# Transformer layer with two causal attention branches and a top-2 expert block

A Trainium2 kernel in raw Bass, and a series of changes to it. Each change is traced through the code, then its result is given.

At build time Python generators record instructions into one `Queue` per engine, and `play` later emits each list in that order. Each recorded instruction with `inc=True` raises its engine's semaphore by 1, a DMA raises its stream's by 16, and the resulting tokens, kept in `T` and `free`, are the waits of later instructions. Iteration b of the main loop records the score maxima of batch b + 1 (`max_unit`), the Exp and PV work of batch b (`exp_unit`, `pv_unit`), and starts `prep(b + 2)`. `step()` resumes every pending generator once, so `prep`, `finish_max`, `norm`, `tail` and `moe` interleave with the main units while sharing the three `MISC` PSUM banks through the first-in first-out list `misc_free`. A lookup with `T.get` gives a wait only if the other generator has already recorded its token, so the order of recording matters.

## The kernel

This version passes the check below.

~~~python
from contextlib import ExitStack
import numpy as np
import concourse.bass as bass
from concourse import mybir
F32 = mybir.dt.float32
F32R = mybir.dt.float32r
BF16 = mybir.dt.bfloat16
ALU = mybir.AluOpType
ACT = mybir.ActivationFunctionType
AX = mybir.AxisListType
H = 16
D = 128
S = 256
EPS = 1e-5
BIG = -1e30
class Queue:
    def __init__(self, name, sem):
        self.name, self.sem, self.count, self.items, self.seen = name, sem, 0, [], {}
    def wait(self, tokens):
        for t in tokens:
            if t is None:
                continue
            sem, value = t
            if self.seen.get(id(sem), 0) < value:
                self.seen[id(sem)] = value
                self.items.append(lambda e, sem=sem, value=value: e.wait_ge(sem, value))
    def run(self, f, *tokens, inc=True):
        self.wait(tokens)
        if not inc:
            self.items.append(f)
            return None
        self.count += 1
        self.items.append(lambda e, f=f, s=self.sem: f(e).then_inc(s, 1))
        return (self.sem, self.count)
    def play(self, e):
        for f in self.items:
            f(e)
def build(nc, I, out, NB):
    ctx = ExitStack()
    with ctx:
        def sb(name, shape, dt=F32):
            return ctx.enter_context(nc.sbuf_tensor(name, shape, dt))
        def sem(name):
            return ctx.enter_context(nc.semaphore(name))
        pe, dve, act, pool = (Queue(n, sem("s_" + n)) for n in ("pe", "dve", "act", "pool"))
        sp = Queue("sp", None)
        class Stream:
            def __init__(self, name):
                self.sem, self.count = sem("d_" + name), 0
            def start(self, dst, src, *tokens):
                sp.wait(tokens)
                self.count += 16
                sp.items.append(lambda e, s=self.sem: e.dma_start(dst, src).then_inc(s, 16))
                return (self.sem, self.count)
        psum = [ctx.enter_context(nc.psum_tensor(f"ps{i}", [128, 512], F32)) for i in range(8)]
        MX, EX, PV, MISC = psum[0:2], psum[2:4], psum[4], psum[5:8]
        xs = sb("xs", [128, 16, 128])
        qsA = [sb(f"qsA{i}", [98, H, S], BF16) for i in range(2)]
        ksA = [sb(f"ksA{i}", [98, H, S], BF16) for i in range(2)]
        qsB = [sb(f"qsB{i}", [98, H, S], F32R) for i in range(2)]
        ks1 = [sb(f"ks1{i}", [98, S], F32R) for i in range(2)]
        ks2 = [sb(f"ks2{i}", [98, S], F32R) for i in range(2)]
        vA = [sb(f"vA{i}", [128, 2, H, 32]) for i in range(3)]
        vB = [sb(f"vB{i}", [128, 2, 32]) for i in range(3)]
        PT = [sb(f"PT{i}", [128, 512]) for i in range(4)]
        R0 = [sb(f"R0{i}", [128, H, 8]) for i in range(2)]
        R1 = [sb(f"R1{i}", [128, H, 4]) for i in range(2)]
        negm = [sb(f"negm{i}", [128, 32]) for i in range(2)]
        cA = sb("cA", [128, 2, 32], BF16)
        cB = sb("cB", [128, 2, 32], F32R)
        ident = sb("ident", [128, 128])
        identb = sb("identb", [128, 128], BF16)
        maskb = sb("maskb", [128, 128], BF16)
        cs4 = sb("cs4", [128, 2, 2, S])
        kcs = sb("kcs", [96, 2, S])
        wqA = sb("wqA", [128, 128])
        wkA = sb("wkA", [128, 128])
        wvA = sb("wvA", [128, 128])
        wmA = sb("wmA", [128, 128])
        cols = sb("cols", [128, 5])
        crow = sb("crow", [128, 128])
        wqx = sb("wqx", [128, 768])
        wkk = sb("wkk", [128, 208])
        wvo = sb("wvo", [128, 2, 128])
        gw = sb("gw", [128, 8])
        gb = sb("gb", [128, 8])
        pri = sb("pri", [128, 8])
        wgs = sb("wgs", [128, 576])
        wus = sb("wus", [128, 576])
        wds = sb("wds", [128, 5, 128])
        self_ = sb("self_", [16, 4, 128])
        selr = sb("selr", [16, 4, 128], F32R)
        half = sb("half", [128, 16])
        xT = sb("xT", [128, 512])
        xn = [sb(f"xn{i}", [128, 2, 128]) for i in range(4)]
        h1 = sb("h1", [128, 2, 128])
        fA = sb("fA", [128, 2, S])
        rA = sb("rA", [128, 2, S])
        pA = sb("pA", [128, 3, 2, S], BF16)
        tc_ = sb("tc_", [128, 2, 2, S])
        ts_ = sb("ts_", [128, 2, 2, S])
        pB = sb("pB", [128, 2, 3, 2, S], F32R)
        kt_ = sb("kt_", [96, 3, S])
        OT = [sb(f"OT{i}", [128, 512]) for i in range(2)]
        rden = [sb(f"rden{i}", [128, 16]) for i in range(2)]
        AT = sb("AT", [128, 2, 128])
        BT = sb("BT", [128, 2, 256])
        aT = sb("aT", [128, 768])
        yz = sb("yz", [128, 4, 4, 128])
        yy, zz = [yz[:, i] for i in range(2)], [yz[:, 2 + i] for i in range(2)]
        x2 = sb("x2", [128, 4, 128])
        x2T = sb("x2T", [128, 512])
        hT = sb("hT", [128, 5, 512])
        th = [sb(f"th{i}", [128, 512]) for i in range(2)]
        cbs = [sb(f"cbs{i}", [128, 512]) for i in range(2)]
        st = sb("st", [128, 8, 6])
        mv = sb("mv", [128, 8, 2])
        sm = sb("sm", [128, 8, 16])
        rt = sb("rt", [128, 12, 4, 8])
        rs = sb("rs", [128, 12, 4])
        ct2 = sb("ct2", [16, 512], F32R)
        sq = dT = x2[:].rearrange("p i c -> p (i c)")
        scrA = [nc.dram_tensor(f"scrA{i}", (128, 3, 2, S), BF16).ap() for i in range(2)]
        scrB = [nc.dram_tensor(f"scrB{i}", (12, 128, S), F32).ap() for i in range(2)]
        misc_free = [(i, None) for i in range(3)]
        def take(n):
            if len(misc_free) < n:
                return None
            got = [misc_free.pop(0) for _ in range(n)]
            return [(MISC[i], i, t) for i, t in got]
        def give(i, token):
            misc_free.append((i, token))
        def mm(o, l, r, start, stop):
            return lambda e: e.matmul(o, l, r, start=start, stop=stop, skip_group_check=True)
        def bc(ap, n):
            return ap.unsqueeze(1).broadcast_to([ap.shape[0], n, ap.shape[1]])
        def bl(ap, n):
            return ap.unsqueeze(len(ap.shape)).broadcast_to([*ap.shape, n])
        dx = [Stream(f"x{i}") for i in range(4)]
        tx = {}
        T = {}
        def load_x(c):
            if 2 * c < NB:
                j = c % 4
                tx[2 * c] = tx[2 * c + 1] = dx[j].start(xs[:, 4 * j:4 * j + 4, :], I["x"][512 * c:512 * c + 512, :].rearrange("(n p) c -> p n c", p=128),
                                                        T.get(("z", 2 * c - 8)), T.get(("z", 2 * c - 7)))
        load_x(0)
        dw = Stream("w")
        raw = hT[0:32, 0:4, :].rearrange("p f t -> p (f t)").rearrange("p (h c) -> p h c", h=H)
        raw2 = sb("raw2", [32, H, 16])
        raw3 = yz[0:32].rearrange("p i t c -> p (i t) c")
        for dst, src in (
            (ident[:], I["ident"]), (cs4[:, 0], I["cs"]), (kcs[:], I["kcs"]), (fA[:, 0, 0:128], I["mask"]),
            (wqA[:], I["Wq"]), (wkA[:], I["Wk"]), (wvA[:], I["Wv"]), (wmA[:], I["Wm"]), (cols[:], I["cols"]),
            (crow[:], I["bm"].broadcast_to([128, 128])), (raw, I["WnT"]), (raw2[:], I["WkvbT"]), (raw3, I["WoN"]),
            (wqx[:, 256:768], I["Wx"]), (wkk[:], I["Wkk"]), (gw[:], I["Wgate"]),
            (gb[:], I["eb"].broadcast_to([128, 8])), (pri[:], I["pri"].broadcast_to([128, 8])), (self_[:], I["sel"]),
            (wgs[:, 0:512].rearrange("p (e i) -> p e i", e=8), I["Wg"].rearrange("e c i -> c e i")), (wgs[:, 512:576], I["sWg"][0]),
            (wus[:, 0:512].rearrange("p (e i) -> p e i", e=8), I["Wu"].rearrange("e c i -> c e i")), (wus[:, 512:576], I["sWu"][0]),
            (wds[:, 0:4, :], I["Wd"].rearrange("(t e) i c -> (e i) t c", e=2)), (wds[0:64, 4, :], I["sWd"][0]),
        ):
            tw = dw.start(dst, src)
        load_x(1)
        W = {}
        W["idb"] = dve.run(lambda e: e.tensor_copy(identb[:], ident[:]), tw)
        W["mask"] = dve.run(lambda e: e.tensor_copy(maskb[:], fA[:, 0, 0:128]), tw)
        w1, w2 = cols[:, 2:3], cols[:, 3:4]
        W["wkk"] = dve.run(lambda e: e.tensor_scalar(wkk[:], wkk[:], w1, None, ALU.mult), tw)
        W["wx"] = dve.run(lambda e: e.tensor_scalar(wqx[:, 256:768], wqx[:, 256:768], w1, None, ALU.mult), tw)
        W["gw"] = dve.run(lambda e: e.tensor_scalar(gw[:], gw[:], w2, None, ALU.mult), tw)
        W["wg"] = dve.run(lambda e: e.tensor_scalar(wgs[:], wgs[:], w2, None, ALU.mult), tw)
        W["wu"] = dve.run(lambda e: e.tensor_scalar(wus[:], wus[:], w2, None, ALU.mult), tw)
        dve.run(lambda e: e.tensor_scalar(wds[:, 0:4, :], wds[:, 0:4, :], 0.5, None, ALU.mult), tw)
        W["wd"] = dve.run(lambda e: e.tensor_scalar(wds[0:64, 4, :], wds[0:64, 4, :], 0.5, None, ALU.mult), tw)
        W["sel"] = dve.run(lambda e: e.tensor_copy(selr[:], self_[:]), tw)
        W["half"] = pool.run(lambda e: e.memset(half[:], -0.5))
        W["cs"] = Stream("cs").start(cs4[:, 1], I["sn"])
        for i in range(2):
            pool.run(lambda e, i=i: e.memset(qsA[i][:], 0.0))
            W["zq", i] = (pool.sem, pool.count)
            W["zk0", i] = dve.run(lambda e, i=i: e.memset(ksA[i][:], 0.0))
            W["zk", i] = dve.run(lambda e, i=i: e.memset(ksA[i][96:98, :, :], 1.0), W["zk0", i])
            dve.run(lambda e, i=i: e.memset(ks1[i][96:98, :].bitcast(F32), 1.0))
            W["ks", i] = dve.run(lambda e, i=i: e.memset(ks2[i][96:98, :].bitcast(F32), 0.0))
        for i in range(3):
            W["v0", i] = dve.run(lambda e, i=i: e.memset(vA[i][:], 0.0))
            W["v1", i] = dve.run(lambda e, i=i: e.memset(vB[i][:], 0.0))
            dve.run(lambda e, i=i: e.memset(vA[i][:, :, :, 8:9], 1.0), W["v0", i])
            W["v", i] = dve.run(lambda e, i=i: e.memset(vB[i][:, :, 16:17], 1.0), W["v1", i])
        (bk, bi, bt), = take(1)
        for h in range(H):
            t = pe.run(mm(bk[:, 16 * h:16 * h + 16], raw[:, h, :], raw2[:, h, :], h == 0, h == H - 1), tw)
        W["wn"] = dve.run(lambda e, bk=bk: e.tensor_scalar(wqx[:, 0:256], bk[:, 0:256], w1, None, ALU.mult), t)
        give(bi, W["wn"])
        (bk, bi, bt), = take(1)
        for h in range(H):
            t = pe.run(mm(bk[:, 16 * h:16 * h + 16], raw3[:, h, :], raw2[:, h, :], h == 0, h == H - 1), tw, bt)
        t = dve.run(lambda e, bk=bk: e.tensor_copy(aT[:, 0:256], bk[:, 0:256]), t)
        give(bi, t)
        (bk, bi, bt), = take(1)
        for a in range(2):
            t2 = pe.run(lambda e, a=a, bk=bk: e.transpose(bk[:, 128 * a:128 * a + 128], aT[:, 128 * a:128 * a + 128], ident[:]), t, tw, bt)
        W["wvo"] = dve.run(lambda e, bk=bk: e.tensor_copy(wvo[:], bk[:, 0:256].rearrange("p (a c) -> p a c", a=2)), t2)
        give(bi, W["wvo"])
        (bk, bi, bt), = take(1)
        t = dve.run(lambda e: e.tensor_copy(sq[:, 0:128], cols[:, 4:5].broadcast_to([128, 128])), tw)
        t = pe.run(mm(bk[:, 0:128], sq[:, 0:128], wmA[:], True, True), t, bt)
        W["crow"] = dve.run(lambda e, bk=bk: e.tensor_tensor(crow[:], bk[:, 0:128], crow[:], ALU.add), t)
        give(bi, W["crow"])
        def stats(b):
            c = slice(2 * (b % 8), 2 * (b % 8) + 2)
            w = T.get(("mvfree", b - 4))
            o = 2 * (b % 4)
            for i in range(2):
                t = dve.run(lambda e, i=i: e.bn_stats(st[:, o + i, :], xs[:, 2 * (b % 8) + i, :]), tx[b], w)
                t = dve.run(lambda e, i=i: e.bn_aggr(mv[:, o + i, :], st[:, o + i, :]), t)
            t0 = dve.run(lambda e: e.tensor_scalar(sm[:, 0, c], mv[:, o:o + 2, 1], EPS, None, ALU.add), t)
            t6 = dve.run(lambda e: e.tensor_copy(sm[:, 6, c], mv[:, o:o + 2, 0]), t)
            t1 = pool.run(lambda e: e.tensor_tensor(sm[:, 1, c], sm[:, 0, c], half[:, 0:2], ALU.pow), t0, W["half"])
            yield
            t2 = dve.run(lambda e: e.tensor_tensor(sm[:, 2, c], sm[:, 1, c], sm[:, 1, c], ALU.mult), t1)
            t3 = dve.run(lambda e: e.tensor_tensor(sm[:, 3, c], sm[:, 2, c], mv[:, o:o + 2, 1], ALU.mult), t2)
            T["mvfree", b] = t3
            t4 = dve.run(lambda e: e.tensor_scalar(sm[:, 7, c], sm[:, 3, c], EPS, None, ALU.add), t3)
            t5 = pool.run(lambda e: e.tensor_tensor(sm[:, 4, c], sm[:, 7, c], half[:, 0:2], ALU.pow), t4)
            yield
            t = dve.run(lambda e: e.tensor_tensor(sm[:, 5, c], sm[:, 1, c], sm[:, 4, c], ALU.mult), t5, t1)
            T["stats", b] = t
        dA = [(Stream(f"aw{i}"), Stream(f"ar{i}")) for i in range(2)]
        dB = [(Stream(f"bw{i}"), Stream(f"br{i}")) for i in range(2)]
        def bank(n=1):
            while True:
                got = take(n)
                if got:
                    return got
                yield
        def prep(b):
            s = sl = b % 2
            s3 = b % 3
            yield from stats(b)
            X = xn[b % 4]
            tn = []
            for i in range(2):
                j = 2 * (b % 8) + i
                tn.append(dve.run(lambda e, i=i, j=j: e.tensor_scalar(X[:, i, :], xs[:, j, :], sm[:, 6, j:j + 1], sm[:, 1, j:j + 1],
                                                          ALU.subtract, ALU.mult), T["stats", b], T.get(("xnfree", b - 4))))
                tn.append(dve.run(lambda e, i=i, j=j: e.tensor_scalar(h1[:, i, :], xs[:, j, :], sm[:, 6, j:j + 1], sm[:, 5, j:j + 1],
                                                          ALU.subtract, ALU.mult), T["stats", b], T.get(("h1free", b - 1))))
            T["xn", b] = tn[2]
            yield
            (bk, bi, bt), = yield from bank()
            for i in range(2):
                pe.run(lambda e, i=i, bk=bk: e.transpose(bk[:, 128 * i:128 * i + 128], X[:, i, :], ident[:]), bt, tn[-1], tw, inc=False)
            for i in range(2):
                t = pe.run(lambda e, i=i, bk=bk: e.transpose(bk[:, 256 + 128 * i:384 + 128 * i], h1[:, i, :], ident[:]))
            T["h1free", b] = t
            txt = act.run(lambda e, bk=bk: e.activation(xT[:], bk[:], ACT.Copy), t, T.get(("xTfree", b - 1)))
            give(bi, txt)
            yield
            xnT, h1T = xT[:, 0:256], xT[:, 256:512]
            (bk, bi, bt), = yield from bank()
            pe.run(mm(bk[:, 0:256], wqA[:], xnT, True, True), bt, tw, txt, inc=False)
            t = pe.run(mm(bk[:, 256:512], wkA[:], xnT, False, True))
            yield
            fw = T.get(("fAfree", b - 1))
            act.run(lambda e, bk=bk: e.activation(fA[:, 0, :], bk[:, 0:256], ACT.Identity, bias=cols[:, 0:1]), t, fw, W["mask"])
            tf = act.run(lambda e, bk=bk: e.activation(fA[:, 1, :], bk[:, 256:512], ACT.Identity, bias=cols[:, 1:2]))
            give(bi, tf)
            pw = T.get(("pAfree", b - 1))
            yield
            th_ = dve.run(lambda e: e.tensor_copy(pA[:, 0], fA[:]), tf, pw)
            yield
            tr = pool.run(lambda e: e.tensor_tensor(rA[:], fA[:], pA[:, 0], ALU.subtract), th_, T.get(("rAfree", b - 1)))
            T["fAfree", b] = tr
            yield
            (bk, bi, bt), = yield from bank()
            pe.run(mm(bk[:, 0:256], wqx[:, 0:128], h1T, True, True), bt, W["wn"], W["wx"], inc=False)
            t = pe.run(mm(bk[:, 256:512], wqx[:, 128:256], h1T, False, True))
            bw = T.get(("pBfree", b - 1))
            yield
            tm = dve.run(lambda e: e.tensor_copy(pA[:, 1], rA[:]), tr)
            bk3 = bk[:].rearrange("p (a t) -> p a t", a=2)
            t1 = act.run(lambda e, bk3=bk3: e.activation(pB[:, 0, 0], bk3, ACT.Copy), t, bw)
            yield
            t2 = dve.run(lambda e, bk3=bk3: e.tensor_tensor(pB[:, 1, 0], bk3, pB[:, 0, 0].bitcast(F32), ALU.subtract), t1)
            give(bi, t2)
            yield
            tl = pool.run(lambda e: e.tensor_tensor(pA[:, 2], rA[:], pA[:, 1], ALU.subtract), tm)
            T["rAfree", b] = tl
            t = dA[sl][0].start(scrA[sl], pA[:], tl, T.get(("ardone", b - 2)))
            T["pAfree", b] = t
            while b >= 2 and ("expend", 0, b - 2) not in T:
                yield
            xf = T.get(("expend", 0, b - 2))
            for q, dst, order, z in ((0, qsA[s], (0, 0, 0, 1, 1, 2), W["zq", s]), (1, ksA[s], (0, 1, 2, 0, 1, 0), W["zk", s])):
                for r, part in enumerate(order):
                    t3 = dA[sl][1].start(dst[8 * r:8 * r + 8, :, :], scrA[sl][:, part, q, :].rearrange("(h d) t -> d h t", d=8), t, xf, z)
            T["ardone", b] = T["stA", b] = t3
            (bk, bi, bt), = yield from bank()
            for i in range(2):
                pe.run(mm(bk[:, 128 * i:128 * i + 128], xT[:, 128 * i:128 * i + 128], wvA[:], i == 0, True), bt, inc=False)
            for i in range(2):
                t = pe.run(mm(bk[:, 256 + 16 * i:272 + 16 * i], xT[:, 256 + 128 * i:384 + 128 * i], wkk[:, 192:208], False, True))
            yield
            act.run(lambda e, bk=bk: e.activation(vA[s3][:, :, :, 0:8], bk[:, 0:256].rearrange("p (a h d) -> p a h d", a=2, h=H), ACT.Copy), t, T.get(("pvdone", b - 3)), W["v", s3])
            t = act.run(lambda e, bk=bk: e.activation(vB[s3][:, :, 0:16], bk[:, 256:288].rearrange("p (a r) -> p a r", a=2), ACT.Copy))
            give(bi, t)
            T["v", b] = t
            yield
            trs = []
            for a in range(2):
                (bk, bi, bt), = yield from bank()
                pe.run(mm(bk[:, 0:256], wqx[:, 256 + 128 * a:384 + 128 * a], h1T, True, True), bt, inc=False)
                t = pe.run(mm(bk[:, 256:512], wqx[:, 512 + 128 * a:640 + 128 * a], h1T, False, True))
                bk3 = bk[:].rearrange("p (a t) -> p a t", a=2)
                rw = T.get(("rotfree", b - 1))
                yield
                dve.run(lambda e, a=a, bk3=bk3: e.tensor_tensor(tc_[:, a], bk3, cs4[:, 0], ALU.mult), t, rw)
                for x in range(2):
                    t2 = dve.run(lambda e, a=a, bk3=bk3, x=x: e.tensor_tensor(ts_[:, a, 1 - x], bk3[:, x, :], cs4[:, 1, x, :], ALU.mult), W["cs"], rw)
                give(bi, t2)
                trs.append(pool.run(lambda e, a=a: e.tensor_tensor(tc_[:, a], tc_[:, a], ts_[:, a], ALU.add), t2))
                yield
            rot = tc_[:].rearrange("p a x t -> p x a t")
            t1 = act.run(lambda e: e.activation(pB[:, 0, 1:3], rot, ACT.Copy), trs[-1], bw)
            yield
            tb = dve.run(lambda e: e.tensor_tensor(pB[:, 1, 1:3], rot, pB[:, 0, 1:3].bitcast(F32), ALU.subtract), t1)
            T["rotfree", b] = tb
            t2 = dB[sl][0].start(scrB[sl].rearrange("x p t -> p x t"), pB[:].bitcast(F32).rearrange("p u k a t -> p (u k a) t"), tb, T.get(("brdone", b - 2)))
            T["pBfree", b] = t2
            while b >= 2 and ("expend", 1, b - 2) not in T:
                yield
            xf = T.get(("expend", 1, b - 2))
            (bk, bi, bt), = yield from bank()
            pe.run(mm(bk[0:96, 0:256], wkk[:, 0:96], h1T, True, True), bt, W["wkk"], inc=False)
            t = pe.run(mm(bk[0:96, 256:512], wkk[:, 96:192], h1T, False, True))
            T["xTfree", b] = t
            yield
            t = dve.run(lambda e, bk=bk: e.tensor_tensor(kt_[:, 0:2], bk[0:96, :].rearrange("p (a t) -> p a t", a=2), kcs[:], ALU.mult), t, tw, T.get(("ktfree", b - 1)))
            give(bi, t)
            t = dve.run(lambda e: e.tensor_tensor(kt_[:, 2], kt_[:, 0], kt_[:, 1], ALU.add), t)
            t = dve.run(lambda e: e.tensor_copy(ks1[s][0:96, :], kt_[:, 2]), t, xf, W["ks", s])
            t = dve.run(lambda e: e.tensor_tensor(ks2[s][0:96, :], kt_[:, 2], ks1[s][0:96, :].bitcast(F32), ALU.subtract), t)
            T["ktfree", b] = T["ks", b] = t
            for u in range(2):
                for kd in range(3):
                    r0 = 48 * u + 16 * kd
                    src = scrB[sl][6 * u + 2 * kd:6 * u + 2 * kd + 2].rearrange("a (h r) t -> r (a h) t", r=16)
                    t4 = dB[sl][1].start(qsB[s][r0:r0 + 16, :, :].bitcast(F32), src, t2, xf)
            T["brdone", b] = T["stB", b] = t4
            yield
        UNITS = []
        for hh in range(2):
            UNITS += [(0, 8 * hh + 2 * k, 2) for k in range(4)] + [(1, 8 * hh + 4 * k, 4) for k in range(2)]
        free = {}
        def scores(br, s, bkt, unit, K, w):
            kt, h0, n = unit
            q0, qn = 128 * kt, 256 - 128 * kt
            if br == 0:
                for i in range(n):
                    pe.run(mm(bkt[:, qn * i:qn * i + qn], ksA[s][0:K, h0 + i, 128 * kt:128 * kt + 128],
                              qsA[s][0:K, h0 + i, q0:256], i == 0, False), *w, inc=False)
            else:
                o = bkt[:].rearrange("p (h q) -> p h q", h=n)
                r = qsB[s][0:K, h0:h0 + n, q0:256]
                pe.run(mm(o, ks1[s][0:K, 128 * kt:128 * kt + 128], r, True, False), *w, inc=False)
                pe.run(mm(o, ks2[s][0:K, 128 * kt:128 * kt + 128], r, False, False), inc=False)
            o = bkt[:].rearrange("p (h q) -> p h q", h=n)[:, :, 0:128]
            return pe.run(mm(o, identb[:], bc(maskb[:], n), False, True), W["idb"], W["mask"])
        dc = [Stream(f"c{i}") for i in range(2)]
        cnt = {"mx": 0, "ex": 0, "pt": 0}
        def max_unit(br, b, u):
            unit = kt, h0, n = UNITS[u]
            i = cnt["mx"] = cnt["mx"] + 1
            bkt = MX[i % 2]
            w = [free.get(("mx", i % 2)), T["stA", b]] if br == 0 else [free.get(("mx", i % 2)), T["stB", b], T["ks", b]]
            t = scores(br, b % 2, bkt, unit, 96, w)
            red = R0[br][:, h0:h0 + 2, :] if kt == 0 else R1[br][:, h0:h0 + 4, :]
            t = dve.run(lambda e: e.tensor_reduce(red, bkt[:].rearrange("p (c q) -> p c q", q=32), AX.X, ALU.max, apply_transpose=True),
                        t, T.get(("Rfree", br, b - 1)))
            free["mx", i % 2] = t
            T["R", br, b] = t
        def finish_max(br, b):
            s = b % 2
            t = dve.run(lambda e: e.tensor_tensor(R0[br][:, :, 4:8], R0[br][:, :, 4:8], R1[br][:], ALU.max), T["R", br, b])
            yield
            (bk, bi, bt), = yield from bank()
            t = pe.run(lambda e, bk=bk: e.transpose(bk[:, 0:128], R0[br][:].rearrange("p h q -> p (h q)"), ident[:]), t, bt)
            T["Rfree", br, b] = t
            yield
            cc = (cA, cB)[br]
            t = dve.run(lambda e, bk=bk: e.tensor_reduce(negm[br][:], bk[:, 0:128].rearrange("p (k q) -> p q k", k=4), AX.X, ALU.max, negate=True), t)
            give(bi, t)
            t = dve.run(lambda e: e.tensor_copy(cc[:, 0], negm[br][:]), t, T.get(("cdone", br, b - 1)))
            hi = cc[:, 0] if br == 0 else cc[:, 0].bitcast(F32)
            t = dve.run(lambda e: e.tensor_tensor(cc[:, 1], negm[br][:], hi, ALU.subtract), t)
            yield
            for r in range(2):
                dst = (qsA, qsB)[br][s][96 + r:97 + r, :, :]
                src = cc[:, r]
                if br:
                    dst, src = dst.bitcast(F32), src.bitcast(F32)
                t2 = dc[br].start(dst.rearrange("o h (b c) -> o (h b) c", c=32), src, t, T.get(("expend", br, b - 2)), W["zq", s])
            T["cdone", br, b] = t2
        def exp_unit(br, b, u):
            unit = kt, h0, n = UNITS[u]
            i = cnt["ex"] = cnt["ex"] + 1
            bkt = EX[i % 2]
            t = scores(br, b % 2, bkt, unit, 98, [free.get(("ex", i % 2)), T["cdone", br, b]])
            if u == 11:
                T["expend", br, b] = t
            p = i % 4
            t = act.run(lambda e: e.activation(PT[p][:], bkt[:], ACT.Exp, scale=(8.0 ** -0.5, 0.125)[br]), t, free.get(("pt", p)))
            free["ex", i % 2] = t
            return (br, b, u, p, t)
        def pv_unit(br, b, u, p, t):
            kt, h0, n = UNITS[u]
            s = b % 3
            q0, qn = 128 * kt, 256 - 128 * kt
            w = [t, T["v", b]]
            if u % 6 == 0:
                w.append(free.get("pv"))
            for i in range(n):
                h = h0 + i
                g, j = h // 4 % 2, h % 4
                v = vA[s][:, kt, h, :] if br == 0 else vB[s][:, kt, :]
                t = pe.run(mm(PV[32 * j:32 * j + 32, 256 * g + q0:256 * g + 256], v, PT[p][:, qn * i:qn * i + qn],
                              kt == 0 and g == 0, kt == 1), *w, inc=i == n - 1)
            free["pt", p] = t
            T["pvdone", b] = t
            if u % 6 == 5:
                hh = u // 6
                o = cnt["ot"] = cnt.get("ot", 0) + 1
                t = act.run(lambda e: e.activation(OT[o % 2][:], PV[:], ACT.Copy), t, free.get(("ot", o % 2)))
                free["pv"] = t
                gens.append(norm(br, b, hh, o % 2, t))
        def norm(br, b, hh, o, t):
            yield
            (bk, bi, bt), = yield from bank()
            for qt in range(2):
                for g in range(2):
                    c = 256 * qt + 128 * g
                    t2 = pe.run(lambda e, c=c, qt=qt, g=g, bk=bk: e.transpose(bk[:, c:c + 128], OT[o][:, 256 * g + 128 * qt:256 * g + 128 * qt + 128], ident[:]),
                                t, bt, inc=qt + g == 2)
            free["ot", o] = t2
            yield
            d = (8, 16)[br]
            v = bk[:].rearrange("p (q h r) -> p q h r", q=2, h=8)
            rd = rden[o]
            t = dve.run(lambda e: e.reciprocal(rd[:].rearrange("p (q h) -> p q h", q=2), v[:, :, :, d]), t2, free.get(("rd", o)))
            dst = (AT, BT)[br][:].rearrange("p q (h r) -> p q h r", r=d)[:, :, 8 * hh:8 * hh + 8, :]
            t = dve.run(lambda e: e.tensor_tensor(dst, v[:, :, :, 0:d], bl(rd[:].rearrange("p (q h) -> p q h", q=2), d), ALU.mult), t, T.get(("ATfree", b - 1)))
            free["rd", o] = t
            give(bi, t)
            T["norm", b] = t
            if br == 1 and hh == 1:
                gens.append(tail(b))
        def tail(b):
            p, o = b // 2, 2 * (b % 2)
            yp, zp = yy[p % 2], zz[p % 2]
            yield
            (ba, ia, ta), = yield from bank()
            for qt in range(2):
                t = pe.run(lambda e, qt=qt, ba=ba: e.transpose(ba[:, 128 * qt:128 * qt + 128], AT[:, qt, :], ident[:]), T["norm", b], ta, inc=qt == 1)
            t1 = act.run(lambda e, ba=ba: e.activation(aT[:, 0:256], ba[:, 0:256], ACT.Copy), t, T.get(("aTfree", b - 1)), W["wvo"])
            give(ia, t1)
            yield
            (ba, ia, ta), = yield from bank()
            for a in range(2):
                for qt in range(2):
                    c = 256 * a + 128 * qt
                    t = pe.run(lambda e, a=a, qt=qt, c=c, ba=ba: e.transpose(ba[:, c:c + 128], BT[:, qt, 128 * a:128 * a + 128], ident[:]), ta, inc=a + qt == 2)
            T["ATfree", b] = t
            t2 = act.run(lambda e, ba=ba: e.activation(aT[:, 256:768], ba[:], ACT.Copy), t)
            give(ia, t2)
            yield
            (ba, ia, ta), = yield from bank()
            for qt in range(2):
                pe.run(mm(ba[:, 128 * qt:128 * qt + 128], aT[:, 128 * qt:128 * qt + 128], wmA[:], qt == 0, True), t2, ta, inc=False)
            for qt in range(2):
                pe.run(mm(ba[:, 256 + 128 * qt:384 + 128 * qt], aT[:, 256 + 128 * qt:384 + 128 * qt], wvo[:, 0], False, False), inc=False)
                t = pe.run(mm(ba[:, 256 + 128 * qt:384 + 128 * qt], aT[:, 512 + 128 * qt:640 + 128 * qt], wvo[:, 1], False, True))
            T["aTfree", b] = t
            yield
            v = ba[:].rearrange("p (x t c) -> p x t c", x=2, t=2)
            ty = dve.run(lambda e: e.tensor_tensor(yp[:, o:o + 2, :], v[:, 1], xn[b % 4][:], ALU.add), t, T.get(("odone", p - 2)))
            T["xnfree", b] = ty
            tz = dve.run(lambda e: e.tensor_tensor(zp[:, o:o + 2, :], v[:, 0], xs[:, 2 * (b % 8):2 * (b % 8) + 2, :], ALU.add))
            give(ia, tz)
            tz = pool.run(lambda e: e.tensor_tensor(zp[:, o:o + 2, :], zp[:, o:o + 2, :], yp[:, o:o + 2, :], ALU.add), tz, ty)
            tz = pool.run(lambda e: e.tensor_tensor(zp[:, o:o + 2, :], zp[:, o:o + 2, :], bc(crow[:], 2), ALU.add), tz, W["crow"])
            T["z", b] = tz
            T["y", b] = ty
            if b % 2:
                gens.append(moe(p))
        dout = [Stream(f"o{i}") for i in range(2)]
        def moe(p):
            yp, zp = yy[p % 2], zz[p % 2]
            ty = T["y", 2 * p + 1]
            wm = T.get(("moedone", p - 1))
            for i in range(4):
                t = act.run(lambda e, i=i: e.activation(sq[:, 128 * i:128 * i + 128], yp[:, i, :], ACT.Square, accum_out=rs[:, 0, i:i + 1]), ty, wm, W["crow"])
            yield
            t = dve.run(lambda e: e.tensor_scalar(rs[:, 1], rs[:, 0], 1.0 / 128, EPS, ALU.mult, ALU.add), t)
            t = pool.run(lambda e: e.tensor_tensor(rs[:, 2], rs[:, 1], half[:, 0:4], ALU.pow), t)
            yield
            t = pool.run(lambda e: e.tensor_tensor(x2[:], yp, bl(rs[:, 2], 128), ALU.mult), t)
            yield
            yield
            (bk, bi, bt), = yield from bank()
            for i in range(4):
                t2 = pe.run(lambda e, i=i, bk=bk: e.transpose(bk[:, 128 * i:128 * i + 128], x2[:, i, :], ident[:]), t, bt, inc=i == 3)
            tx2 = act.run(lambda e, bk=bk: e.activation(x2T[:], bk[:], ACT.Copy), t2)
            give(bi, tx2)
            yield
            (bk, bi, bt), = yield from bank()
            for i in range(4):
                t = pe.run(mm(bk[:, 8 * i:8 * i + 8], x2T[:, 128 * i:128 * i + 128], gw[:], i == 0, True), tx2, bt, W["gw"], inc=i == 3)
            L, DD, EE, Q1, O1, D2, Q2, O2, WW = (rt[:, i] for i in range(9))
            yield
            t = dve.run(lambda e, bk=bk: e.tensor_tensor(L, bk[:, 0:32].rearrange("p (i x) -> p i x", i=4), bc(gb[:], 4), ALU.add), t, tw)
            give(bi, t)
            t = dve.run(lambda e: e.tensor_reduce(rs[:, 3], L, AX.X, ALU.max), t)
            td = dve.run(lambda e: e.tensor_tensor(DD, L, bl(rs[:, 3], 8), ALU.subtract), t)
            te = act.run(lambda e: e.activation(EE, DD, ACT.Exp), td)
            t = dve.run(lambda e: e.scalar_tensor_tensor(Q1, DD, 0.0, bc(pri[:], 4), ALU.is_ge, ALU.mult), td)
            t = dve.run(lambda e: e.tensor_reduce(rs[:, 4], Q1, AX.X, ALU.max), t)
            t = dve.run(lambda e: e.tensor_tensor(O1, Q1, bl(rs[:, 4], 8), ALU.is_equal), t)
            yield
            t = dve.run(lambda e: e.scalar_tensor_tensor(D2, O1, BIG, DD, ALU.mult, ALU.add), t)
            yield
            t = dve.run(lambda e: e.tensor_reduce(rs[:, 5], D2, AX.X, ALU.max), t)
            t = dve.run(lambda e: e.tensor_tensor(Q2, D2, bl(rs[:, 5], 8), ALU.is_ge), t)
            t = dve.run(lambda e: e.tensor_tensor(Q2, Q2, bc(pri[:], 4), ALU.mult), t)
            yield
            t = dve.run(lambda e: e.tensor_reduce(rs[:, 6], Q2, AX.X, ALU.max), t)
            t = dve.run(lambda e: e.tensor_tensor(O2, Q2, bl(rs[:, 6], 8), ALU.is_equal), t)
            t = dve.run(lambda e: e.tensor_tensor(O2, O2, O1, ALU.add), t)
            yield
            t = dve.run(lambda e: e.tensor_tensor(WW, O2, EE, ALU.mult), t, te)
            t = dve.run(lambda e: e.tensor_reduce(rs[:, 7], WW, AX.X, ALU.add), t)
            t = dve.run(lambda e: e.reciprocal(rs[:, 8], rs[:, 7]), t)
            yield
            CC = rt[:, 9:11].rearrange("p a i x -> p (a i x)").rearrange("p (i x) -> p i x", i=4)
            t = dve.run(lambda e: e.tensor_tensor(WW, WW, bl(rs[:, 8], 8), ALU.mult), t)
            hi32 = chi[:]
            t = dve.run(lambda e: e.tensor_copy(hi32, WW), t)
            t1 = dve.run(lambda e: e.tensor_copy(CC[:, :, 0:8], hi32.bitcast(F32)), t)
            t = dve.run(lambda e: e.tensor_tensor(CC[:, :, 8:16], WW, hi32.bitcast(F32), ALU.subtract), t)
            yield
            (bk, bi, bt), = yield from bank()
            for i in range(4):
                t2 = pe.run(lambda e, i=i, bk=bk: e.transpose(bk[0:16, 128 * i:128 * i + 128], CC[:, i, :], ident[:]), t, bt, inc=i == 3)
            tct = act.run(lambda e, bk=bk: e.activation(ct2[:], bk[0:16, :], ACT.Copy), t2)
            give(bi, tct)
            yield
            for f in range(5):
                M = 128 if f < 4 else 64
                a, c = th[f % 2][0:M, :], cbs[f % 2]
                if f < 4:
                    (bk, bi, bt), = yield from bank()
                    t = pe.run(mm(bk[:], selr[:, f, :], ct2[:], True, True), tct, bt, W["sel"])
                    tc = act.run(lambda e, bk=bk, c=c: e.activation(c[:], bk[:], ACT.Copy), t, free.get(("cbs", f % 2)))
                    give(bi, tc)
                (bg, ig, tg), (bu, iu, tu) = yield from bank(2)
                t = pe.run(mm(bg[0:M, :], wgs[:, 128 * f:128 * f + M], x2T[:], True, True), tg, W["wg"])
                t1 = act.run(lambda e, bg=bg, a=a, M=M: e.activation(a, bg[0:M, :], ACT.Tanh, scale=0.5), t, free.get(("th", f % 2)))
                yield
                t2 = pe.run(mm(bu[0:M, :], wus[:, 128 * f:128 * f + M], x2T[:], True, True), tu, W["wu"])
                yield
                t = dve.run(lambda e, bg=bg, a=a, M=M: e.scalar_tensor_tensor(a, a, 1.0, bg[0:M, :], ALU.add, ALU.mult), t1)
                give(ig, t)
                t3 = dve.run(lambda e, bu=bu, a=a, M=M, f=f: e.tensor_tensor(hT[0:M, f, :] if f == 4 else a, a, bu[0:M, :], ALU.mult), t, t2)
                give(iu, t3)
                if f < 4:
                    t3 = pool.run(lambda e, a=a, c=c, f=f: e.tensor_tensor(hT[:, f, :], a, c[:], ALU.mult), t3, tc)
                    free["cbs", f % 2] = t3
                free["th", f % 2] = t3
                T["h", f] = t3
                yield
            (bk, bi, bt), = yield from bank()
            for f in range(5):
                M = 128 if f < 4 else 64
                t = pe.run(mm(bk[:], wds[0:M, f, :], hT[0:M, f, :], f == 0, f == 4), bt, W["wd"], T["h", f], inc=f == 4)
                if f in (1, 3):
                    yield
            t = act.run(lambda e, bk=bk: e.activation(dT[:], bk[:], ACT.Copy), t)
            give(bi, t)
            yield
            (bk, bi, bt), = yield from bank()
            for i in range(4):
                t2 = pe.run(lambda e, i=i, bk=bk: e.transpose(bk[:, 128 * i:128 * i + 128], dT[:, 128 * i:128 * i + 128], ident[:]), t, bt, inc=i == 3)
            o = zp
            yield
            t = dve.run(lambda e, bk=bk: e.tensor_tensor(o, bk[:].rearrange("p (i c) -> p i c", i=4), zp[:], ALU.add), t2, T["z", 2 * p], T["z", 2 * p + 1], T.get(("odone", p - 2)))
            give(bi, t)
            T["moedone", p] = t
            T["odone", p] = dout[p % 2].start(out[512 * p:512 * p + 512, :].rearrange("(n p) c -> p n c", p=128), o, t)
        chi = sb("chi", [128, 4, 8], F32R)
        gens = []
        def step():
            for g in list(gens):
                try:
                    next(g)
                except StopIteration:
                    gens.remove(g)
        def drain(g):
            for _ in g:
                pass
        drain(prep(0))
        PVLAG = 2
        for b in range(-1, NB + 1):
            if b >= 0 and b % 2 == 0:
                load_x(b // 2 + 2)
            pending = []
            for k in range(24):
                br, u = divmod(k, 12)
                if k == 8 and b + 2 < NB:
                    gens.append(prep(b + 2))
                if u == 0:
                    while b + 1 < NB and (("stA", "stB")[br], b + 1) not in T:
                        step()
                    while 0 <= b < NB and ("cdone", br, b) not in T:
                        step()
                if 0 <= b + 1 < NB:
                    max_unit(br, b + 1, u)
                    if u == 11:
                        gens.append(finish_max(br, b + 1))
                step()
                if 0 <= b < NB:
                    pending.append(exp_unit(br, b, u))
                    if len(pending) > PVLAG:
                        pv_unit(*pending.pop(0))
                step()
            for x in pending:
                pv_unit(*x)
        while gens:
            step()
        sp.wait([T["odone", p] for p in range(max(0, NB // 2 - 2), NB // 2)])
        block = ctx.enter_context(nc.Block())
        @block.sync
        def _(e):
            sp.play(e)
        @block.tensor
        def _(e):
            pe.play(e)
        @block.vector
        def _(e):
            dve.play(e)
        @block.scalar
        def _(e):
            act.play(e)
        @block.gpsimd
        def _(e):
            pool.play(e)
def layout(inputs):
    f = {k: np.asarray(v) for k, v in inputs.items()}
    A, B = "L0_attn_", "L0_ffn_"
    a = {"x": f[A + "x"].reshape(-1, 128)}
    for n in ("Wq", "Wk", "Wv", "Wm"):
        a[n] = f[A + n]
    a["cols"] = np.stack([f[A + "bq"], f[A + "bk"], f[B + "w_ln1"], f[B + "w_ln2"], f[A + "bv"]], axis=1)
    a["bm"] = f[A + "bm"].reshape(1, 128)
    wq = f[B + "Wq"].reshape(128, 16, 64)
    a["WnT"] = wq[:, :, 0:32].transpose(2, 1, 0)
    a["Wx"] = np.concatenate([wq[:, :, 32::2].reshape(128, 256), wq[:, :, 33::2].reshape(128, 256)], axis=1)
    a["WkvbT"] = f[B + "Wkvb"].reshape(16, 16, 32).transpose(2, 1, 0)
    a["WoN"] = f[B + "Wo"].reshape(16, 64, 128)[:, 0:32, :].transpose(1, 0, 2)
    kv = f[B + "Wkva"]
    lat, k0, k1 = kv[:, 0:16], kv[:, 16::2], kv[:, 17::2]
    a["Wkk"] = np.concatenate([lat, k0, k1] * 2 + [lat, k1, k0] * 2 + [lat], axis=1)
    a["Wgate"] = f[B + "Wgate"]
    a["eb"] = f[B + "expert_bias"].reshape(1, 8)
    for n in ("Wg", "Wu", "Wd", "sWg", "sWu", "sWd"):
        a[n] = f[B + n]
    t = np.arange(256, dtype=np.float32)
    freqs = (np.float32(1.0) / np.float32(100000.0) ** (np.arange(0, 32, 2, dtype=np.float32) / np.float32(32))).astype(np.float32)
    ang = np.outer(t, freqs).astype(np.float32)
    cos, sin = np.cos(ang).T.astype(np.float32), np.sin(ang).T.astype(np.float32)
    a["cs"] = np.stack([np.tile(cos, (8, 1))] * 2, axis=1)
    a["sn"] = np.stack([np.tile(sin, (8, 1)), -np.tile(sin, (8, 1))], axis=1)
    one, zero = np.ones((16, 256), np.float32), np.zeros((16, 256), np.float32)
    a["kcs"] = np.stack([np.concatenate([one, cos, cos] * 2), np.concatenate([zero, -sin, sin] * 2)], axis=1)
    a["ident"] = np.eye(128, dtype=np.float32)
    a["mask"] = np.where(np.arange(128)[:, None] > np.arange(128)[None, :], np.float32(BIG), np.float32(0))
    a["pri"] = (8 - np.arange(8, dtype=np.float32)).reshape(1, 8)
    k, m = np.arange(16)[:, None, None], np.arange(128)[None, None, :]
    a["sel"] = (k % 8 == 2 * np.arange(4)[None, :, None] + m // 64).astype(np.float32)
    return {n: np.ascontiguousarray(v) for n, v in a.items()}
def kernel(**inputs):
    import concourse.bacc as _bacc
    from concourse.bass_utils import run_bass_kernel_spmd as _run
    nc = _bacc.Bacc("TRN2", target_bir_lowering=False, num_devices=1)
    arrays, aps = {}, {}
    for name, v in layout(inputs).items():
        arrays[f"in_{name}"] = v
        aps[name] = nc.dram_tensor(f"in_{name}", v.shape, mybir.dt.from_np(v.dtype), kind="ExternalInput").ap()
    n = arrays["in_x"].shape[0]
    o = nc.dram_tensor("out_0", (n, 128), F32, kind="ExternalOutput").ap()
    build(nc, aps, o, n // 256)
    r = _run(nc, [arrays], core_ids=[0])
    return r.results[0]["out_0"].reshape(inputs["L0_attn_x"].shape)
~~~

## The check

Each version is built for the chip and then run in the instruction-level simulator with its race detector on. The run must end, and the outputs must be finite and agree with the reference within bounds. A version can fail by a data race (a PSUM bank conflict among them), a semaphore race, a deadlock, NaN or inf, wrong values, a read of memory that it has not written, or a refusal by the build. The simulator fills memory that was never written with NaN and refuses most reads of bytes that still belong to an earlier tile.

## Change 1, to the kernel above

~~~diff
--- before.py
+++ after.py
@@ -217,13 +217,11 @@
             t0 = dve.run(lambda e: e.tensor_scalar(sm[:, 0, c], mv[:, o:o + 2, 1], EPS, None, ALU.add), t)
             t6 = dve.run(lambda e: e.tensor_copy(sm[:, 6, c], mv[:, o:o + 2, 0]), t)
             t1 = pool.run(lambda e: e.tensor_tensor(sm[:, 1, c], sm[:, 0, c], half[:, 0:2], ALU.pow), t0, W["half"])
-            yield
             t2 = dve.run(lambda e: e.tensor_tensor(sm[:, 2, c], sm[:, 1, c], sm[:, 1, c], ALU.mult), t1)
             t3 = dve.run(lambda e: e.tensor_tensor(sm[:, 3, c], sm[:, 2, c], mv[:, o:o + 2, 1], ALU.mult), t2)
             T["mvfree", b] = t3
             t4 = dve.run(lambda e: e.tensor_scalar(sm[:, 7, c], sm[:, 3, c], EPS, None, ALU.add), t3)
             t5 = pool.run(lambda e: e.tensor_tensor(sm[:, 4, c], sm[:, 7, c], half[:, 0:2], ALU.pow), t4)
-            yield
             t = dve.run(lambda e: e.tensor_tensor(sm[:, 5, c], sm[:, 1, c], sm[:, 4, c], ALU.mult), t5, t1)
             T["stats", b] = t
         dA = [(Stream(f"aw{i}"), Stream(f"ar{i}")) for i in range(2)]
@@ -237,7 +235,9 @@
         def prep(b):
             s = sl = b % 2
             s3 = b % 3
-            yield from stats(b)
+            stats(b)
+            yield
+            yield
             X = xn[b % 4]
             tn = []
             for i in range(2):
@@ -247,7 +247,6 @@
                 tn.append(dve.run(lambda e, i=i, j=j: e.tensor_scalar(h1[:, i, :], xs[:, j, :], sm[:, 6, j:j + 1], sm[:, 5, j:j + 1],
                                                           ALU.subtract, ALU.mult), T["stats", b], T.get(("h1free", b - 1))))
             T["xn", b] = tn[2]
-            yield
             (bk, bi, bt), = yield from bank()
             for i in range(2):
                 pe.run(lambda e, i=i, bk=bk: e.transpose(bk[:, 128 * i:128 * i + 128], X[:, i, :], ident[:]), bt, tn[-1], tw, inc=False)
@@ -261,13 +260,11 @@
             (bk, bi, bt), = yield from bank()
             pe.run(mm(bk[:, 0:256], wqA[:], xnT, True, True), bt, tw, txt, inc=False)
             t = pe.run(mm(bk[:, 256:512], wkA[:], xnT, False, True))
-            yield
             fw = T.get(("fAfree", b - 1))
             act.run(lambda e, bk=bk: e.activation(fA[:, 0, :], bk[:, 0:256], ACT.Identity, bias=cols[:, 0:1]), t, fw, W["mask"])
             tf = act.run(lambda e, bk=bk: e.activation(fA[:, 1, :], bk[:, 256:512], ACT.Identity, bias=cols[:, 1:2]))
             give(bi, tf)
             pw = T.get(("pAfree", b - 1))
-            yield
             th_ = dve.run(lambda e: e.tensor_copy(pA[:, 0], fA[:]), tf, pw)
             yield
             tr = pool.run(lambda e: e.tensor_tensor(rA[:], fA[:], pA[:, 0], ALU.subtract), th_, T.get(("rAfree", b - 1)))
@@ -443,7 +440,6 @@
                     t2 = pe.run(lambda e, c=c, qt=qt, g=g, bk=bk: e.transpose(bk[:, c:c + 128], OT[o][:, 256 * g + 128 * qt:256 * g + 128 * qt + 128], ident[:]),
                                 t, bt, inc=qt + g == 2)
             free["ot", o] = t2
-            yield
             d = (8, 16)[br]
             v = bk[:].rearrange("p (q h r) -> p q h r", q=2, h=8)
             rd = rden[o]
@@ -464,7 +460,6 @@
                 t = pe.run(lambda e, qt=qt, ba=ba: e.transpose(ba[:, 128 * qt:128 * qt + 128], AT[:, qt, :], ident[:]), T["norm", b], ta, inc=qt == 1)
             t1 = act.run(lambda e, ba=ba: e.activation(aT[:, 0:256], ba[:, 0:256], ACT.Copy), t, T.get(("aTfree", b - 1)), W["wvo"])
             give(ia, t1)
-            yield
             (ba, ia, ta), = yield from bank()
             for a in range(2):
                 for qt in range(2):
@@ -481,7 +476,6 @@
                 pe.run(mm(ba[:, 256 + 128 * qt:384 + 128 * qt], aT[:, 256 + 128 * qt:384 + 128 * qt], wvo[:, 0], False, False), inc=False)
                 t = pe.run(mm(ba[:, 256 + 128 * qt:384 + 128 * qt], aT[:, 512 + 128 * qt:640 + 128 * qt], wvo[:, 1], False, True))
             T["aTfree", b] = t
-            yield
             v = ba[:].rearrange("p (x t c) -> p x t c", x=2, t=2)
             ty = dve.run(lambda e: e.tensor_tensor(yp[:, o:o + 2, :], v[:, 1], xn[b % 4][:], ALU.add), t, T.get(("odone", p - 2)))
             T["xnfree", b] = ty
~~~

The change turns stats from a generator into a plain call followed by two yields in prep, and removes further yields from prep, norm and tail. Two things are to be checked: whether stats(b) runs its whole body and sets T["stats", b] before prep reads it, and whether every T.get lookup in norm and tail, such as ("ATfree", b - 1), finds its token already recorded.

Without its two `yield` lines, `stats` is an ordinary function, so `stats(b)` runs through `T["stats", b] = t` before `prep` reaches its own two yields. Inside, `t2` waits for `t1`, `t5` for `t4`, and the last multiply for `t5, t1`. Each token comes from a `run` call already made, so the vector and pool queues form no circle.

`norm(1, b - 1, 1)` is appended after k = 23. In iteration b, with two `step()` calls per k, it yields in call 1 and appends `tail(b - 1)` in call 2. That `tail` yields in call 3 and records `T["ATfree", b - 1]` in call 4. `norm(0, b, 0)` is appended at k = 7 and looks the token up in call 17. No generator keeps a bank over more than two yields, so the 13 calls between cover bank waits.

The norm that sets `("rd", o)` started at least 22 calls before, the previous `tail` 48. `("odone", p - 2)` has 144 calls for the 33 resumptions of `moe`. Every lookup whose earlier batch exists finds its token.

Verdict: it passes the check.

Result: the version passed the check.

## Change 2, on top of change 1

~~~diff
--- before.py
+++ after.py
@@ -269,16 +269,13 @@
             yield
             tr = pool.run(lambda e: e.tensor_tensor(rA[:], fA[:], pA[:, 0], ALU.subtract), th_, T.get(("rAfree", b - 1)))
             T["fAfree", b] = tr
-            yield
             (bk, bi, bt), = yield from bank()
             pe.run(mm(bk[:, 0:256], wqx[:, 0:128], h1T, True, True), bt, W["wn"], W["wx"], inc=False)
             t = pe.run(mm(bk[:, 256:512], wqx[:, 128:256], h1T, False, True))
             bw = T.get(("pBfree", b - 1))
-            yield
             tm = dve.run(lambda e: e.tensor_copy(pA[:, 1], rA[:]), tr)
             bk3 = bk[:].rearrange("p (a t) -> p a t", a=2)
             t1 = act.run(lambda e, bk3=bk3: e.activation(pB[:, 0, 0], bk3, ACT.Copy), t, bw)
-            yield
             t2 = dve.run(lambda e, bk3=bk3: e.tensor_tensor(pB[:, 1, 0], bk3, pB[:, 0, 0].bitcast(F32), ALU.subtract), t1)
             give(bi, t2)
             yield
@@ -298,12 +295,10 @@
                 pe.run(mm(bk[:, 128 * i:128 * i + 128], xT[:, 128 * i:128 * i + 128], wvA[:], i == 0, True), bt, inc=False)
             for i in range(2):
                 t = pe.run(mm(bk[:, 256 + 16 * i:272 + 16 * i], xT[:, 256 + 128 * i:384 + 128 * i], wkk[:, 192:208], False, True))
-            yield
             act.run(lambda e, bk=bk: e.activation(vA[s3][:, :, :, 0:8], bk[:, 0:256].rearrange("p (a h d) -> p a h d", a=2, h=H), ACT.Copy), t, T.get(("pvdone", b - 3)), W["v", s3])
             t = act.run(lambda e, bk=bk: e.activation(vB[s3][:, :, 0:16], bk[:, 256:288].rearrange("p (a r) -> p a r", a=2), ACT.Copy))
             give(bi, t)
             T["v", b] = t
-            yield
             trs = []
             for a in range(2):
                 (bk, bi, bt), = yield from bank()
@@ -311,7 +306,6 @@
                 t = pe.run(mm(bk[:, 256:512], wqx[:, 512 + 128 * a:640 + 128 * a], h1T, False, True))
                 bk3 = bk[:].rearrange("p (a t) -> p a t", a=2)
                 rw = T.get(("rotfree", b - 1))
-                yield
                 dve.run(lambda e, a=a, bk3=bk3: e.tensor_tensor(tc_[:, a], bk3, cs4[:, 0], ALU.mult), t, rw)
                 for x in range(2):
                     t2 = dve.run(lambda e, a=a, bk3=bk3, x=x: e.tensor_tensor(ts_[:, a, 1 - x], bk3[:, x, :], cs4[:, 1, x, :], ALU.mult), W["cs"], rw)
@@ -494,13 +488,10 @@
             wm = T.get(("moedone", p - 1))
             for i in range(4):
                 t = act.run(lambda e, i=i: e.activation(sq[:, 128 * i:128 * i + 128], yp[:, i, :], ACT.Square, accum_out=rs[:, 0, i:i + 1]), ty, wm, W["crow"])
-            yield
             t = dve.run(lambda e: e.tensor_scalar(rs[:, 1], rs[:, 0], 1.0 / 128, EPS, ALU.mult, ALU.add), t)
             t = pool.run(lambda e: e.tensor_tensor(rs[:, 2], rs[:, 1], half[:, 0:4], ALU.pow), t)
             yield
             t = pool.run(lambda e: e.tensor_tensor(x2[:], yp, bl(rs[:, 2], 128), ALU.mult), t)
-            yield
-            yield
             (bk, bi, bt), = yield from bank()
             for i in range(4):
                 t2 = pe.run(lambda e, i=i, bk=bk: e.transpose(bk[:, 128 * i:128 * i + 128], x2[:, i, :], ident[:]), t, bt, inc=i == 3)
@@ -511,7 +502,6 @@
             for i in range(4):
                 t = pe.run(mm(bk[:, 8 * i:8 * i + 8], x2T[:, 128 * i:128 * i + 128], gw[:], i == 0, True), tx2, bt, W["gw"], inc=i == 3)
             L, DD, EE, Q1, O1, D2, Q2, O2, WW = (rt[:, i] for i in range(9))
-            yield
             t = dve.run(lambda e, bk=bk: e.tensor_tensor(L, bk[:, 0:32].rearrange("p (i x) -> p i x", i=4), bc(gb[:], 4), ALU.add), t, tw)
             give(bi, t)
             t = dve.run(lambda e: e.tensor_reduce(rs[:, 3], L, AX.X, ALU.max), t)
@@ -522,15 +512,12 @@
             t = dve.run(lambda e: e.tensor_tensor(O1, Q1, bl(rs[:, 4], 8), ALU.is_equal), t)
             yield
             t = dve.run(lambda e: e.scalar_tensor_tensor(D2, O1, BIG, DD, ALU.mult, ALU.add), t)
-            yield
             t = dve.run(lambda e: e.tensor_reduce(rs[:, 5], D2, AX.X, ALU.max), t)
             t = dve.run(lambda e: e.tensor_tensor(Q2, D2, bl(rs[:, 5], 8), ALU.is_ge), t)
             t = dve.run(lambda e: e.tensor_tensor(Q2, Q2, bc(pri[:], 4), ALU.mult), t)
-            yield
             t = dve.run(lambda e: e.tensor_reduce(rs[:, 6], Q2, AX.X, ALU.max), t)
             t = dve.run(lambda e: e.tensor_tensor(O2, Q2, bl(rs[:, 6], 8), ALU.is_equal), t)
             t = dve.run(lambda e: e.tensor_tensor(O2, O2, O1, ALU.add), t)
-            yield
             t = dve.run(lambda e: e.tensor_tensor(WW, O2, EE, ALU.mult), t, te)
             t = dve.run(lambda e: e.tensor_reduce(rs[:, 7], WW, AX.X, ALU.add), t)
             t = dve.run(lambda e: e.reciprocal(rs[:, 8], rs[:, 7]), t)
@@ -541,7 +528,6 @@
             t = dve.run(lambda e: e.tensor_copy(hi32, WW), t)
             t1 = dve.run(lambda e: e.tensor_copy(CC[:, :, 0:8], hi32.bitcast(F32)), t)
             t = dve.run(lambda e: e.tensor_tensor(CC[:, :, 8:16], WW, hi32.bitcast(F32), ALU.subtract), t)
-            yield
             (bk, bi, bt), = yield from bank()
             for i in range(4):
                 t2 = pe.run(lambda e, i=i, bk=bk: e.transpose(bk[0:16, 128 * i:128 * i + 128], CC[:, i, :], ident[:]), t, bt, inc=i == 3)
@@ -561,7 +547,6 @@
                 t1 = act.run(lambda e, bg=bg, a=a, M=M: e.activation(a, bg[0:M, :], ACT.Tanh, scale=0.5), t, free.get(("th", f % 2)))
                 yield
                 t2 = pe.run(mm(bu[0:M, :], wus[:, 128 * f:128 * f + M], x2T[:], True, True), tu, W["wu"])
-                yield
                 t = dve.run(lambda e, bg=bg, a=a, M=M: e.scalar_tensor_tensor(a, a, 1.0, bg[0:M, :], ALU.add, ALU.mult), t1)
                 give(ig, t)
                 t3 = dve.run(lambda e, bu=bu, a=a, M=M, f=f: e.tensor_tensor(hT[0:M, f, :] if f == 4 else a, a, bu[0:M, :], ALU.mult), t, t2)
@@ -585,7 +570,6 @@
             for i in range(4):
                 t2 = pe.run(lambda e, i=i, bk=bk: e.transpose(bk[:, 128 * i:128 * i + 128], dT[:, 128 * i:128 * i + 128], ident[:]), t, bt, inc=i == 3)
             o = zp
-            yield
             t = dve.run(lambda e, bk=bk: e.tensor_tensor(o, bk[:].rearrange("p (i c) -> p i c", i=4), zp[:], ALU.add), t2, T["z", 2 * p], T["z", 2 * p + 1], T.get(("odone", p - 2)))
             give(bi, t)
             T["moedone", p] = t
@@ -620,7 +604,6 @@
                     max_unit(br, b + 1, u)
                     if u == 11:
                         gens.append(finish_max(br, b + 1))
-                step()
                 if 0 <= b < NB:
                     pending.append(exp_unit(br, b, u))
                     if len(pending) > PVLAG:
~~~

The change removes yields from prep and moe and one of the two step() calls per iteration of the main loop. Two things are to be checked: whether moe(p - 1) has recorded T["moedone", p - 1] when moe(p) looks it up before writing sq, and whether norm has set free["ot", o] before pv_unit next copies PV into that OT buffer.

`moe` keeps 18 yields: five before the `f` loop, ten in it, two among the `wds` matmuls and one after `dT`. It therefore ends in 19 resumptions. `tail(2p - 1)` appends `moe(p - 1)` in iteration 2p and `tail(2p + 1)` appends `moe(p)` in iteration 2p + 2, 48 `step()` calls later, which leaves 29 for bank waits. `T["moedone", p - 1]` is recorded by then, and it follows the transposes that last read `dT`, the storage of `sq`.

`pv_unit` copies PV at k = 7, 13, 19 and in the flush after k = 23, alternating two OT buffers. The same buffer returns after at least 11 calls. `norm` sets `free["ot", o]` in its second resumption unless all three banks are held. That needs the pair of `moe` plus one bank of `prep` or `finish_max`, and each of these goes back at the holder's next resumption.

`prep(b + 1)` is released by `("expend", 1, b - 1)` at k = 23 and ends a few calls later, before `prep(b + 2)` is appended at k = 8, so its lookups are filled too.

Verdict: it passes the check.

Result: the version passed the check.

## Change 3, on top of change 2

~~~diff
--- before.py
+++ after.py
@@ -113,6 +113,7 @@
         hT = sb("hT", [128, 5, 512])
         th = [sb(f"th{i}", [128, 512]) for i in range(2)]
         cbs = [sb(f"cbs{i}", [128, 512]) for i in range(2)]
+        dT = sb("dT", [128, 512])
         st = sb("st", [128, 8, 6])
         mv = sb("mv", [128, 8, 2])
         sm = sb("sm", [128, 8, 16])
@@ -314,7 +315,6 @@
                 yield
             rot = tc_[:].rearrange("p a x t -> p x a t")
             t1 = act.run(lambda e: e.activation(pB[:, 0, 1:3], rot, ACT.Copy), trs[-1], bw)
-            yield
             tb = dve.run(lambda e: e.tensor_tensor(pB[:, 1, 1:3], rot, pB[:, 0, 1:3].bitcast(F32), ALU.subtract), t1)
             T["rotfree", b] = tb
             t2 = dB[sl][0].start(scrB[sl].rearrange("x p t -> p x t"), pB[:].bitcast(F32).rearrange("p u k a t -> p (u k a) t"), tb, T.get(("brdone", b - 2)))
@@ -326,7 +326,6 @@
             pe.run(mm(bk[0:96, 0:256], wkk[:, 0:96], h1T, True, True), bt, W["wkk"], inc=False)
             t = pe.run(mm(bk[0:96, 256:512], wkk[:, 96:192], h1T, False, True))
             T["xTfree", b] = t
-            yield
             t = dve.run(lambda e, bk=bk: e.tensor_tensor(kt_[:, 0:2], bk[0:96, :].rearrange("p (a t) -> p a t", a=2), kcs[:], ALU.mult), t, tw, T.get(("ktfree", b - 1)))
             give(bi, t)
             t = dve.run(lambda e: e.tensor_tensor(kt_[:, 2], kt_[:, 0], kt_[:, 1], ALU.add), t)
@@ -374,11 +373,9 @@
         def finish_max(br, b):
             s = b % 2
             t = dve.run(lambda e: e.tensor_tensor(R0[br][:, :, 4:8], R0[br][:, :, 4:8], R1[br][:], ALU.max), T["R", br, b])
-            yield
             (bk, bi, bt), = yield from bank()
             t = pe.run(lambda e, bk=bk: e.transpose(bk[:, 0:128], R0[br][:].rearrange("p h q -> p (h q)"), ident[:]), t, bt)
             T["Rfree", br, b] = t
-            yield
             cc = (cA, cB)[br]
             t = dve.run(lambda e, bk=bk: e.tensor_reduce(negm[br][:], bk[:, 0:128].rearrange("p (k q) -> p q k", k=4), AX.X, ALU.max, negate=True), t)
             give(bi, t)
~~~

The change allocates a [128, 512] tensor dT above the line that binds sq and dT to x2, and removes yields from prep and finish_max. Two things are to be checked: whether finish_max's transpose of R0 waits for the tensor_tensor that merges R1 into it, and whether all sb allocations together fit in an SBUF partition.

`finish_max` keeps the token of the merging `tensor_tensor` in `t`, and the transpose is recorded with `t, bt` as waits. A yield only moves the place of recording, so PE still reads `R0` after the merge. In `prep`, `tb` waits for `t1` and the `kt_` multiply for its matmul in the same way.

Each `sb` tensor is entered into `ctx`, which stays open until the build ends. The later `sq = dT = x2[:]...` rebinds a name and returns no storage, so the new tensor occupies 512 × 4 = 2,048 bytes per partition that nothing uses. The `sb` lines from `xs` to `rs`, with it, add up to 210,868 bytes.

The Trainium skill's page "SBUF — State Buffer" gives 224 KiB less 16 KiB of scratch, 212,992 bytes. `ct2` then asks for 2,048 of at most 2,124, and only 76 remain for the allocator's alignment (`cols` is 20 bytes) and any bytes of its own. Allocation stops at `ct2` if these need more, and otherwise at the next tensor, the 1,024 bytes of `raw2`. With `raw2` and `chi` the list needs 214,068 bytes, at least 1,076 more than exist.

Verdict: the build refuses it.

Result: the version was refused by the build.

~~~text
AssertionError: ran out of SBUF while allocating tensor ct2 (dt.float32r[16, 512]); need 2048B, have 1952B (base=227392, top=229344)
  line 674, in kernel: build(nc, aps, o, n // 256)
  line 122, in build: ct2 = sb("ct2", [16, 512], F32R)
  line 42, in sb: return ctx.enter_context(nc.sbuf_tensor(name, shape, dt))
~~~

## Change 4, on top of change 2

~~~diff
--- before.py
+++ after.py
@@ -314,7 +314,6 @@
                 yield
             rot = tc_[:].rearrange("p a x t -> p x a t")
             t1 = act.run(lambda e: e.activation(pB[:, 0, 1:3], rot, ACT.Copy), trs[-1], bw)
-            yield
             tb = dve.run(lambda e: e.tensor_tensor(pB[:, 1, 1:3], rot, pB[:, 0, 1:3].bitcast(F32), ALU.subtract), t1)
             T["rotfree", b] = tb
             t2 = dB[sl][0].start(scrB[sl].rearrange("x p t -> p x t"), pB[:].bitcast(F32).rearrange("p u k a t -> p (u k a) t"), tb, T.get(("brdone", b - 2)))
@@ -326,7 +325,6 @@
             pe.run(mm(bk[0:96, 0:256], wkk[:, 0:96], h1T, True, True), bt, W["wkk"], inc=False)
             t = pe.run(mm(bk[0:96, 256:512], wkk[:, 96:192], h1T, False, True))
             T["xTfree", b] = t
-            yield
             t = dve.run(lambda e, bk=bk: e.tensor_tensor(kt_[:, 0:2], bk[0:96, :].rearrange("p (a t) -> p a t", a=2), kcs[:], ALU.mult), t, tw, T.get(("ktfree", b - 1)))
             give(bi, t)
             t = dve.run(lambda e: e.tensor_tensor(kt_[:, 2], kt_[:, 0], kt_[:, 1], ALU.add), t)
@@ -349,8 +347,8 @@
             q0, qn = 128 * kt, 256 - 128 * kt
             if br == 0:
                 for i in range(n):
-                    pe.run(mm(bkt[:, qn * i:qn * i + qn], ksA[s][0:K, h0 + i, 128 * kt:128 * kt + 128],
-                              qsA[s][0:K, h0 + i, q0:256], i == 0, False), *w, inc=False)
+                    t = pe.run(mm(bkt[:, qn * i:qn * i + qn], ksA[s][0:K, h0 + i, 128 * kt:128 * kt + 128],
+                                  qsA[s][0:K, h0 + i, q0:256], i == 0, i == n - 1 and K == 98), *w, inc=i == n - 1 and K == 98)
             else:
                 o = bkt[:].rearrange("p (h q) -> p h q", h=n)
                 r = qsB[s][0:K, h0:h0 + n, q0:256]
@@ -374,11 +372,9 @@
         def finish_max(br, b):
             s = b % 2
             t = dve.run(lambda e: e.tensor_tensor(R0[br][:, :, 4:8], R0[br][:, :, 4:8], R1[br][:], ALU.max), T["R", br, b])
-            yield
             (bk, bi, bt), = yield from bank()
             t = pe.run(lambda e, bk=bk: e.transpose(bk[:, 0:128], R0[br][:].rearrange("p h q -> p (h q)"), ident[:]), t, bt)
             T["Rfree", br, b] = t
-            yield
             cc = (cA, cB)[br]
             t = dve.run(lambda e, bk=bk: e.tensor_reduce(negm[br][:], bk[:, 0:128].rearrange("p (k q) -> p q k", k=4), AX.X, ALU.max, negate=True), t)
             give(bi, t)
~~~

The change sets stop and a pe increment on the last branch-0 score matmul when K is 98, and removes yields from prep and finish_max. Two things are to be checked: whether the mask matmul still accumulates onto bkt after a matmul with stop set, and whether the token scores returns covers the last write to bkt before the Exp reads it.

In branch 0 only `i == 0` starts a group. The other score matmuls write fresh columns, and 2 × 256 or 4 × 128 columns set the written-bits of the whole bank. The mask matmul has `start=False`. The Trainium skill's page "PSUM — Partial Sum Buffer" states that the last-matmul flag acts like no flag and that bits stay set until the next first one. The mask therefore adds to columns 0:128 of every head, and `skip_group_check=True` stands on each `mm`.

With K = 98 the last score matmul raises `pe.count` by one and carries one `then_inc`, so counts and increments agree. Its token goes into `t`, but `scores` still returns the mask matmul's token, one higher, and that matmul is the last write to `bkt`. Matmuls complete in program order, so the Exp's wait covers them all. With K = 96, `inc` is False, `run` returns None and nothing uses it.

In `finish_max` the transpose takes the merge's token `t`; in `prep`, `tb` takes `t1`. The removed yields carried no wait.

Verdict: it passes the check.

Result: the version passed the check.

## Change 5, on top of change 2

~~~diff
--- before.py
+++ after.py
@@ -314,7 +314,6 @@
                 yield
             rot = tc_[:].rearrange("p a x t -> p x a t")
             t1 = act.run(lambda e: e.activation(pB[:, 0, 1:3], rot, ACT.Copy), trs[-1], bw)
-            yield
             tb = dve.run(lambda e: e.tensor_tensor(pB[:, 1, 1:3], rot, pB[:, 0, 1:3].bitcast(F32), ALU.subtract), t1)
             T["rotfree", b] = tb
             t2 = dB[sl][0].start(scrB[sl].rearrange("x p t -> p x t"), pB[:].bitcast(F32).rearrange("p u k a t -> p (u k a) t"), tb, T.get(("brdone", b - 2)))
@@ -326,7 +325,6 @@
             pe.run(mm(bk[0:96, 0:256], wkk[:, 0:96], h1T, True, True), bt, W["wkk"], inc=False)
             t = pe.run(mm(bk[0:96, 256:512], wkk[:, 96:192], h1T, False, True))
             T["xTfree", b] = t
-            yield
             t = dve.run(lambda e, bk=bk: e.tensor_tensor(kt_[:, 0:2], bk[0:96, :].rearrange("p (a t) -> p a t", a=2), kcs[:], ALU.mult), t, tw, T.get(("ktfree", b - 1)))
             give(bi, t)
             t = dve.run(lambda e: e.tensor_tensor(kt_[:, 2], kt_[:, 0], kt_[:, 1], ALU.add), t)
@@ -374,11 +372,9 @@
         def finish_max(br, b):
             s = b % 2
             t = dve.run(lambda e: e.tensor_tensor(R0[br][:, :, 4:8], R0[br][:, :, 4:8], R1[br][:], ALU.max), T["R", br, b])
-            yield
             (bk, bi, bt), = yield from bank()
             t = pe.run(lambda e, bk=bk: e.transpose(bk[:, 0:128], R0[br][:].rearrange("p h q -> p (h q)"), ident[:]), t, bt)
             T["Rfree", br, b] = t
-            yield
             cc = (cA, cB)[br]
             t = dve.run(lambda e, bk=bk: e.tensor_reduce(negm[br][:], bk[:, 0:128].rearrange("p (k q) -> p q k", k=4), AX.X, ALU.max, negate=True), t)
             give(bi, t)
@@ -458,9 +454,9 @@
             for a in range(2):
                 for qt in range(2):
                     c = 256 * a + 128 * qt
-                    t = pe.run(lambda e, a=a, qt=qt, c=c, ba=ba: e.transpose(ba[:, c:c + 128], BT[:, qt, 128 * a:128 * a + 128], ident[:]), ta, inc=a + qt == 2)
+                    t = pe.run(lambda e, a=a, qt=qt, c=c: e.transpose(ba[:, c:c + 128], BT[:, qt, 128 * a:128 * a + 128], ident[:]), ta, inc=a + qt == 2)
             T["ATfree", b] = t
-            t2 = act.run(lambda e, ba=ba: e.activation(aT[:, 256:768], ba[:], ACT.Copy), t)
+            t2 = act.run(lambda e: e.activation(aT[:, 256:768], ba[:], ACT.Copy), t)
             give(ia, t2)
             yield
             (ba, ia, ta), = yield from bank()
~~~

The change removes yields from prep and finish_max, and drops the ba=ba default from the BT transpose and the following aT copy lambdas in tail. Two things are to be checked: whether those lambdas, when played, address the bank guarded by ta and released through ia, and whether finish_max's transpose of R0 waits for the max that merges R1.

`ba` is a local of `tail`, and the third `yield from bank()` rebinds it before anything is played. The BT transposes and the aT copy therefore address the third bank, while `ta` and `ia` belong to the second.

`misc_free` is first-in first-out. In iteration b + 1, `norm(1, b, 1)` takes a bank at k = 1 and returns it last, with the token that is also `T["norm", b]`. At k = 3 `tail` takes and returns the other two, so its third take, at k = 4, is norm's bank. Nobody intervenes: `prep(b + 2)` and `finish_max(1, b + 1)` end at k = 0, the next `prep` comes at k = 8, and `moe`, never short of a bank since no other generator holds one over a yield, fills k = 5 to 23 of even iterations with 19 resumptions.

PE waits for `T["norm", b]` before the AT transposes, hence before BT's. The next matmuls there wait for `t2`, the copy.

In `finish_max` the transpose waits for the merge's token `t`, yield or not.

Verdict: it passes the check.

Result: the version passed the check.
